# A change to a kernel

A Trainium2 kernel in Tile for eight cores. Each change is traced through the code before it is run; then its result is given, and at the end why.

## The inputs

From the reference program:

~~~python
kernel_name = 'mk_sandwich_d1_jaxref_r4_7a4c79'
_drawn_inputs = setup_float32
def setup_float32(seed: int=0):
    np.random.seed(seed)
    _w = jnp.asarray
    def _L0_attn_setup():
        import jax, jax.numpy as jnp
        import numpy as np
        B, N, D = (8, 256, 256)
        H = 16
        HD = D // H
        key = jax.random.key(0)
        ks = jax.random.split(key, 5)
        s = 0.02
        return {'x': jax.random.normal(ks[0], (B, N, D), dtype=jnp.float32), 'w_attn': jax.random.normal(ks[1], (D, 3 * D), dtype=jnp.float32) * s, 'b_attn': jnp.zeros((3 * D,), dtype=jnp.float32), 'w_proj': jax.random.normal(ks[2], (D, D), dtype=jnp.float32) * s, 'b_proj': jnp.zeros((D,), dtype=jnp.float32)}
    _L0_attn_in = _L0_attn_setup()
    def _L0_ffn_setup():
        import jax, jax.numpy as jnp
        import numpy as np
        D_IN, D_HID = (256, 1024)
        def _ternary(key, shape):
            return jax.random.randint(key, shape, -1, 2).astype(jnp.float32)
        def _tlin(x, w, s):
            return jnp.einsum('bsi,oi->bso', x, w) * s
        key = jax.random.key(0)
        ks = jax.random.split(key, 12)
        inv = lambda fan: 1.0 / np.sqrt(fan).astype(np.float32)
        return {'x': jax.random.normal(ks[0], (4, 512, D_IN), dtype=jnp.float32), 'w1_w': _ternary(ks[1], (D_HID, D_IN)), 'w1_s': jax.random.uniform(ks[2], (D_HID,), dtype=jnp.float32) * inv(D_IN), 'w2_w': _ternary(ks[3], (D_HID, D_IN)), 'w2_s': jax.random.uniform(ks[4], (D_HID,), dtype=jnp.float32) * inv(D_IN), 'h1_w': _ternary(ks[5], (D_HID, D_HID)), 'h1_s': jax.random.uniform(ks[6], (D_HID,), dtype=jnp.float32) * inv(D_HID), 'h2_w': _ternary(ks[7], (D_HID, D_HID)), 'h2_s': jax.random.uniform(ks[8], (D_HID,), dtype=jnp.float32) * inv(D_HID), 'w3_w': _ternary(ks[9], (D_IN, D_HID)), 'w3_s': jax.random.uniform(ks[10], (D_IN,), dtype=jnp.float32) * inv(D_HID)}
    _L0_ffn_in = _L0_ffn_setup()
    _d = {'L0_attn_x': _L0_attn_in['x'], 'L0_attn_w_attn': _L0_attn_in['w_attn'], 'L0_attn_b_attn': _L0_attn_in['b_attn'], 'L0_attn_w_proj': _L0_attn_in['w_proj'], 'L0_attn_b_proj': _L0_attn_in['b_proj'], 'L0_ffn_w1_w': _L0_ffn_in['w1_w'], 'L0_ffn_w1_s': _L0_ffn_in['w1_s'], 'L0_ffn_w2_w': _L0_ffn_in['w2_w'], 'L0_ffn_w2_s': _L0_ffn_in['w2_s'], 'L0_ffn_h1_w': _L0_ffn_in['h1_w'], 'L0_ffn_h1_s': _L0_ffn_in['h1_s'], 'L0_ffn_h2_w': _L0_ffn_in['h2_w'], 'L0_ffn_h2_s': _L0_ffn_in['h2_s'], 'L0_ffn_w3_w': _L0_ffn_in['w3_w'], 'L0_ffn_w3_s': _L0_ffn_in['w3_s']}
    _x0 = _d['L0_attn_x']
    _d['L0_attn_x'] = jax.random.normal(jax.random.fold_in(jax.random.key(0), 1), (1, 4096, 256), dtype=_x0.dtype)
    del _x0
    return _d
def setup_float32(seed=0):
    import zlib
    import numpy as np
    out = dict(_drawn_inputs(seed))
    spreads = {'L0_attn_b_attn': (0.0, 0.1), 'L0_attn_b_proj': (0.0, 0.1)}
    factors = {}
    for name, (base, spread) in spreads.items():
        noise = np.random.default_rng([zlib.crc32(name.encode()), seed]).standard_normal(out[name].shape)
        drawn = base * np.exp(spread * noise) if base else spread * noise
        out[name] = jnp.asarray(drawn.astype(out[name].dtype))
    for name, factor in factors.items():
        out[name] = (out[name] * factor).astype(out[name].dtype)
    return out
def setup_inputs():
    return {k: jnp.asarray(v).astype(jnp.bfloat16) for k, v in setup_float32(0).items()}
~~~

## The kernel

This version passes the check below.

~~~python
import numpy as np
import ml_dtypes
from contextlib import ExitStack
import concourse.bass as bass
from concourse import mybir
BF = mybir.dt.bfloat16
F32 = mybir.dt.float32
ACT = mybir.ActivationFunctionType
ALU = mybir.AluOpType
ENG = mybir.EngineType
CORES = ("core_a", "core_b", "hbm")
GROUPS = [list(range(8))]
D = 256
EPS = 1e-5
CHUNKS = [(0, 256), (256, 384), (384, 512)]
BUDGET = 2048
SAFE_SCORE = 60.0
SAFE_ROW = (SAFE_SCORE * 4.0 / 257.0) ** 2 / 16.0
END = "end"
def input_shard_spec():
    return {
        "L0_ffn_w1_w": (CORES, None),
        "L0_ffn_w2_w": (CORES, None),
        "L0_ffn_h1_w": (CORES, None),
        "L0_ffn_h2_w": (CORES, None),
        "L0_ffn_w3_w": (None, CORES),
        "L0_ffn_w1_s": (CORES,),
        "L0_ffn_w2_s": (CORES,),
        "L0_ffn_h1_s": (CORES,),
        "L0_ffn_h2_s": (CORES,),
    }
def _masks():
    k = np.arange(128)[:, None]
    jj = np.arange(16)[None, :]
    return np.stack([(k <= 8 * jj + r) for r in range(8)]).astype(ml_dtypes.bfloat16)
def _slack():
    return (8 * np.arange(128)[:, None] + 7 - np.arange(1032)[None, :]).astype(np.float32)
def _banks(c0, c1):
    total = sum(c1 - max(c0, 16 * kb) for kb in range(32) if 16 * kb < c1)
    nb = -(-total // 512)
    w = -(-total // (nb * 16)) * 16
    out, cur, fill = [], [], 0
    d0, d1 = c0 // 16, c1 // 16
    for kb in ([0] + list(range(max(d0, 1), d1)) + list(range(1, d0))):
        lo = max(c0, 16 * kb)
        while lo < c1:
            n = min(c1 - lo, w - fill)
            cur.append((kb, lo, n, fill))
            fill += n
            lo += n
            if fill == w:
                out.append((cur, fill))
                cur, fill = [], 0
    if cur:
        out.append((cur, fill))
    return out
def kernel(tc, ins, outs):
    nc = tc.nc
    x = ins["L0_attn_x"]
    out = outs[0]
    pid = nc.sync.partition_id()
    iddram = nc.inline_tensor(np.eye(128).astype(ml_dtypes.bfloat16), name="kident")
    mdram = nc.inline_tensor(_masks(), name="kmasks")
    bdram = nc.inline_tensor(np.kron(np.eye(8), np.ones((16, 16))).astype(ml_dtypes.bfloat16), name="kblk")
    fdram = nc.inline_tensor(_slack(), name="kslack")
    with ExitStack() as es:
        P1 = es.enter_context(tc.tile_pool(name="persist", bufs=1))
        PW = es.enter_context(tc.tile_pool(name="work", bufs=3))
        PP = es.enter_context(tc.tile_pool(name="probs", bufs=6))
        SP = es.enter_context(tc.tile_pool(name="psS", bufs=3, space=bass.MemoryType.PSUM))
        OP = es.enter_context(tc.tile_pool(name="psO", bufs=1, space=bass.MemoryType.PSUM))
        MP = es.enter_context(tc.tile_pool(name="psM", bufs=1, space=bass.MemoryType.PSUM))
        e0 = ExitStack()
        P0 = e0.enter_context(tc.tile_pool(name="early", bufs=1))
        def st(nm="s"):
            return SP.tile([128, 2, 512], F32, tag="s", name=nm)
        def mt(nm):
            return MP.tile([128, 512], F32, tag="m", name=nm)[:]
        def ot():
            return OP.tile([128, 512], F32, tag="po", name="po")
        xkv = P0.tile([128, 4, D], BF, name="xkv")
        nc.sync.dma_start(out=xkv[:], in_=x[0].rearrange("(c t p) d -> c p t d", c=8, p=128)[bass.ds(pid, 1)].rearrange("o p t d -> (o p) t d"))
        xq = P1.tile([128, 4, D], BF, name="xq")
        nc.sync.dma_start(out=xq[:], in_=x[0].rearrange("(t p r) d -> r p t d", r=8, p=128)[bass.ds(pid, 1)].rearrange("o p t d -> (o p) t d"))
        dmask = P1.tile([128, 16], BF, name="dmask")
        nc.sync.dma_start(out=dmask[:], in_=mdram[bass.ds(pid, 1)].rearrange("o p f -> (o p) f"))
        wa = P0.tile([128, 2, 768], BF, name="wa")
        nc.scalar.dma_start(out=wa[:], in_=ins["L0_attn_w_attn"][:, :].rearrange("(c p) f -> p c f", p=128))
        ba = P0.tile([1, 768], BF, name="ba")
        nc.scalar.dma_start(out=ba[:], in_=ins["L0_attn_b_attn"][:].unsqueeze(0))
        ident = P1.tile([128, 128], BF, name="ident")
        nc.scalar.dma_start(out=ident[:], in_=iddram[:, :])
        blk = P0.tile([128, 128], BF, name="blk")
        nc.scalar.dma_start(out=blk[:], in_=bdram[:, :])
        wraw = P0.tile([128, 2816], BF, name="wraw")
        nc.sync.dma_start(out=wraw[:, 0:256], in_=ins["L0_ffn_w1_w"][:, :])
        nc.sync.dma_start(out=wraw[:, 256:512], in_=ins["L0_ffn_w2_w"][:, :])
        nc.sync.dma_start(out=wraw[:, 512:1536], in_=ins["L0_ffn_h1_w"][:, :])
        nc.sync.dma_start(out=wraw[:, 1536:2560], in_=ins["L0_ffn_h2_w"][:, :])
        nc.sync.dma_start(out=wraw[:, 2560:2816].rearrange("p (a i) -> p a i", a=2), in_=ins["L0_ffn_w3_w"][:, :].rearrange("(a p) i -> p a i", p=128))
        wp = P1.tile([128, 4, D], BF, name="wp")
        scol = P0.tile([128, 6], BF, name="scol")
        scf = P0.tile([128, 6], F32, name="scf")
        diag = P0.tile([128, 6, 128], BF, name="diag")
        vaug = [P1.tile([128, 32, 8, 32], BF, name=f"vaug{o}") for o in range(2)]
        qT = P1.tile([128, 4, 512], BF, name="qT")
        kown = P0.tile([128, 4, 512], BF, name="kown")
        vown = P0.tile([128, 2, 4, 128], BF, name="vown")
        wown = P0.tile([128, 2816], BF, name="wown")
        kall = P1.tile([128, 4, 8, 512], BF, name="kall")
        vall = [P0.tile([128, 8, 512], BF, name=f"vall{o}") for o in range(2)]
        wall = P1.tile([128, 8, 2816], BF, name="wall")
        two_ones = float(np.array([0x3F803F80], np.uint32).view(np.float32)[0])
        def ln_stats(src_list):
            n = len(src_list)
            st6 = PW.tile([128, n, 6], F32, tag="st6", name="st6")
            mv = PW.tile([128, n, 2], F32, tag="mv", name="mv")
            for i, s in enumerate(src_list):
                nc.vector.bn_stats(st6[:, i, :], s)
            for i, s in enumerate(src_list):
                nc.vector.bn_aggr(mv[:, i, :], st6[:, i, :])
            ve = PW.tile([128, n], F32, tag="ve", name="ve")
            nc.vector.tensor_scalar(ve[:], mv[:, :, 1], EPS, None, ALU.add)
            rs = PW.tile([128, n], F32, tag="rs", name="rs")
            nc.gpsimd.tensor_tensor(rs[:], ve[:], mhalf[:, 0:n], op=ALU.pow)
            return mv, rs
        def normalize(dst, src, mv, rs, t, eng=None):
            (eng or nc.vector).tensor_scalar(dst, src, mv[:, t, 0:1], rs[:, t:t + 1], ALU.subtract, ALU.mult)
        mhalf = P1.tile([128, 8], F32, name="mhalf")
        ones = P1.tile([1, 128], BF, name="ones")
        warm = P1.tile([128, 128], BF, name="warm")
        wqk = P0.tile([128, 2, 2, 16, 32], BF, name="wqk")
        brow = P0.tile([1, 2, 16, 32], BF, name="brow")
        bcol = P0.tile([128, 2, 4], F32, name="bcol")
        onec = P0.tile([128, 1], BF, name="onec")
        bq4 = P0.tile([128, 4], F32, name="bq4")
        flag = P0.tile([1, 1], mybir.dt.int32, name="flag")
        xT = {}
        def spin(n, late=False):
            if n == 0:
                return
            pw = ot()[:] if late else mt("spin")
            for _ in range(n):
                nc.tensor.matmul(pw[:, 0:128], lhsT=warm[:], rhs=warm[:], start=True, stop=True)
        xnt = {}
        def norm(nm, src, mv, rs):
            xnt[nm] = []
            for t in range(4):
                xn = PW.tile([128, D], BF, tag="xn", name="xn", bufs=4)
                normalize(xn[:], src[:, t, :], mv, rs, t)
                xnt[nm].append(xn)
        def trans(nm, h, eng):
            if h == 0:
                xT[nm] = P0.tile([128, 2, 512], BF, name="xT_" + nm)
            ps = st()
            pt = ps[:].rearrange("p a b -> p (a b)").bitcast(BF)
            for i in range(2):
                for c in range(2):
                    nc.tensor.transpose(pt[:, 256 * i + 128 * c:256 * i + 128 * c + 128], xnt[nm][2 * h + i][:, 128 * c:128 * c + 128], ident[:])
            o_ = xT[nm][:, :, 256 * h:256 * h + 256].rearrange("p c (i f) -> p i c f", i=2)
            i_ = pt[:, 0:512].rearrange("p (i c f) -> p i c f", i=2, c=2)
            if eng == "s":
                nc.scalar.copy(o_, i_)
            else:
                nc.vector.tensor_copy(o_, i_)
        def qk(which, nm, Q, dst, eng):
            ps = st()
            for h in range(2):
                for c in range(2):
                    nc.tensor.matmul(ps[:, 0, 256 * h:256 * h + 256], lhsT=wqk[:, which, c, 4 * Q:4 * Q + 4, :].rearrange("p h d -> p (h d)"), rhs=xT[nm][:, c, 256 * h:256 * h + 256], start=(c == 0), stop=(c == 1))
            b = bcol[:, which, Q:Q + 1]
            if which == 0 and eng == "v":
                nc.vector.tensor_scalar(dst, ps[:, 0, :], b, 0.25, ALU.add, ALU.mult)
            elif which == 0:
                nc.scalar.activation(dst, ps[:, 0, :], ACT.Identity, bias=bq4[:, Q:Q + 1], scale=0.25)
            elif eng == "v":
                nc.vector.tensor_scalar(dst, ps[:, 0, :], b, None, ALU.add)
            else:
                nc.scalar.activation(dst, ps[:, 0, :], ACT.Identity, bias=b)
        def vproj(tt):
            ps = st()
            for i in range(2):
                t = 2 * tt + i
                for c in range(2):
                    nc.tensor.matmul(ps[:, i, 0:256], lhsT=xT["kv"][:, c, 128 * t:128 * t + 128], rhs=wa[:, c, 512:768], start=(c == 0), stop=False)
                nc.tensor.matmul(ps[:, i, 0:256], lhsT=ones[:, 0:128], rhs=ba[:, 512:768], start=False, stop=True)
            (nc.vector.tensor_copy if tt else nc.scalar.copy)(vown[:, :, 2 * tt:2 * tt + 2, :].rearrange("p o t f -> p t o f"), ps[:, :, 0:256].rearrange("p t (o f) -> p t o f", o=2))
        with tc.manual_schedule(engines={ENG.PE, ENG.Activation, ENG.DVE, ENG.Pool}):
            nc.vector.memset(warm[:], 0.0)
            nc.vector.memset(ones[:], 1.0)
            nc.vector.memset(mhalf[:], -0.5)
            nc.vector.memset(onec[:], 1.0)
            nc.vector.memset(brow[:], 0.0)
            nc.vector.memset(brow[:, 1, :, 16:17], 1.0)
            nc.gpsimd.memset(wqk[:], 0.0)
            for o in range(2):
                nc.gpsimd.memset(vaug[o][:].rearrange("p k h d -> p (k h) d")[:, :, 16:32].bitcast(F32), two_ones)
            spin(38)
            nc.scalar.copy(brow[:, :, :, 0:16], ba[:, 0:512].rearrange("p (t h d) -> p t h d", t=2, d=16))
            for c in range(2):
                nc.scalar.copy(wqk[:, :, c, :, 0:16], wa[:, c, 0:512].rearrange("p (t h d) -> p t h d", t=2, d=16))
            pg = ot()[:].rearrange("p (a b) -> p a b", a=2)
            for which in range(2):
                for o in range(2):
                    f0 = 256 * which + 128 * o
                    dst = pg[:, which, 128 * o:128 * o + 128]
                    for c in range(2):
                        nc.tensor.matmul(dst, lhsT=wa[:, c, f0:f0 + 128], rhs=wa[:, c, f0:f0 + 128], start=(c == 0), stop=False)
                    nc.tensor.matmul(dst, lhsT=ba[:, f0:f0 + 128], rhs=ba[:, f0:f0 + 128], start=False, stop=True)
            pb = st()
            for which in range(2):
                for Q in range(4):
                    nc.tensor.matmul(pb[:, 0, 4 * which + Q:4 * which + Q + 1], lhsT=brow[:, which, 4 * Q:4 * Q + 4, :].rearrange("p h d -> p (h d)"), rhs=ones[:, 0:1], start=True, stop=True)
            nc.scalar.copy(bcol[:].rearrange("p w q -> p (w q)"), pb[:, 0, 0:8])
            nc.scalar.mul(bq4[:], pb[:, 0, 0:4], 0.25)
            spin(18)
            mvk, rsk = ln_stats([xkv[:, t, :] for t in range(4)])
            mvq, rsq = ln_stats([xq[:, t, :] for t in range(4)])
            norm("kv", xkv, mvk, rsk)
            trans("kv", 0, "s")
            spin(6)
            trans("kv", 1, "s")
            spin(9)
            norm("q", xq, mvq, rsq)
            qk(1, "kv", 0, kown[:, 0, :], "s")
            gq = P0.tile([128, 256], F32, name="gq")
            nc.vector.tensor_tensor(gq[:].rearrange("p (o f) -> p o f", o=2), pg[:, 0, 0:256].rearrange("p (o f) -> p o f", o=2), blk[:].unsqueeze(1).broadcast_to([128, 2, 128]), op=ALU.mult)
            gg = P0.tile([128, 256], F32, name="gg")
            nc.vector.tensor_tensor(gg[:], gq[:], pg[:, 1, 0:256], op=ALU.mult)
            gr = P0.tile([128, 2], F32, name="gr")
            nc.vector.tensor_reduce(gr[:], gg[:].rearrange("p (o f) -> p o f", o=2), axis=mybir.AxisListType.X, op=ALU.add)
            okf = P0.tile([128, 2], BF, name="okf")
            nc.vector.tensor_scalar(okf[:], gr[:], SAFE_ROW, None, ALU.is_le)
            trans("q", 0, "s")
            vproj(0)
            trans("q", 1, "v")
            vproj(1)
            pf = st()
            for o in range(2):
                nc.tensor.matmul(pf[0:1, 0, 0:1], lhsT=okf[:, o:o + 1], rhs=onec[:], start=(o == 0), stop=(o == 1))
            nc.vector.tensor_copy(flag[:], pf[0:1, 0, 0:1])
            qk(0, "q", 0, qT[:, 0, :], "v")
            qk(1, "kv", 1, kown[:, 1, :], "v")
            qk(0, "q", 1, qT[:, 1, :], "s")
            qk(1, "kv", 2, kown[:, 2, :], "v")
            qk(0, "q", 2, qT[:, 2, :], "s")
            nsafe = nc.values_load(flag[0:1, 0:1], min_val=0, max_val=256)
            qk(1, "kv", 3, kown[:, 3, :], "v")
            qk(0, "q", 3, qT[:, 3, :], "s")
        order = [("k", 0), ("v", 0), ("k", 1), ("k", 2), ("v", 1), ("k", 3)]
        with tc.collective(replica_groups=GROUPS, shared_outs=[kall[:]] + [t[:] for t in vall], sems=6) as cc:
            for i, (nm, a) in enumerate(order):
                dst = kall[:, a] if nm == "k" else vall[a][:]
                src = kown[:, a, :] if nm == "k" else vown[:, a, :, :].rearrange("p a f -> p (a f)")
                cc.remote_dma_broadcast_einops(dst, src, remote_sem=cc.sems[i], repeat="R p f -> S p R f")
            for i, (nm, a) in enumerate(order):
                cc.wait_inc(cc.sems[i], 16, acquire=[kall[:, a] if nm == "k" else vall[a][:]])
        with tc.If(nsafe < 256, preferred_fallthrough_block=False):
            slack = wqk[:].rearrange("p a c h d -> p (a c h d)").bitcast(F32)
            pen = wown[:, 0:2048].bitcast(F32)
            sm = xT["kv"][:].rearrange("p c f -> p (c f)").bitcast(F32)
            mneg = xT["q"][:, 0, 0:128]
            mx = PW.tile([128, 8], F32, tag="mx", name="mx", bufs=1)
            mm1 = PW.tile([128, 1], F32, tag="mm1", name="mm1", bufs=1)
            rowm = PW.tile([128, 4], F32, tag="rowm", name="rowm", bufs=1)
            nc.vector.memset(rowm[:], 0.0)
            for p in range(4):
                nc.vector.memset(rowm[32 * p:32 * p + 32, p:p + 1], 1.0)
            qz = [xT["q"][:, 1, 128 * p:128 * p + 128] for p in range(4)]
            tcol = PW.tile([128, 4], F32, tag="tcol", name="tcol", bufs=1)
            nc.sync.dma_start(out=slack, in_=fdram[:, bass.ds(7 - pid, 1024)])
            for t in range(4):
                nc.vector.memset(tcol[:, t:t + 1], 1024.0 * t)
            nc.vector.memset(mneg, 0.0)
            qv = qT[:].rearrange("p q (t f) -> p (q t) f", t=4)
            with tc.For_i(0, 4, 1) as Q:
                with tc.For_i(0, 4, 1) as t:
                    qd = qv[:, bass.ds(4 * Q + t, 1), :].rearrange("p o f -> p (o f)")
                    for p in range(4):
                        nc.vector.tensor_scalar(qz[p], qd, rowm[:, p:p + 1], None, ALU.mult)
                    for g in range(4):
                        nc.vector.tensor_scalar(pen, slack, tcol[:, bass.ds(t, 1)], -1024.0 * g, ALU.add, ALU.add)
                        nc.vector.tensor_scalar(pen, pen, 0.0, 1e30, ALU.min, ALU.mult)
                        for p in range(4):
                            ps = st()
                            for i in range(2):
                                nc.tensor.matmul(ps[:, i, :], lhsT=qz[p], rhs=kall[:, bass.ds(Q, 1), 2 * g + i, :].rearrange("p o f -> p (o f)"), start=True, stop=True)
                            for i in range(2):
                                nc.vector.tensor_tensor(sm, ps[:, i, :], pen[:, 512 * i:512 * i + 512], op=ALU.add)
                                nc.vector.tensor_reduce(mx[:, 4 + i:5 + i], sm, axis=mybir.AxisListType.X, op=ALU.max)
                            if g == 0:
                                nc.vector.tensor_tensor(mx[:, p:p + 1], mx[:, 4:5], mx[:, 5:6], op=ALU.max)
                            else:
                                nc.vector.tensor_tensor(mx[:, 6:7], mx[:, 4:5], mx[:, 5:6], op=ALU.max)
                                nc.vector.tensor_tensor(mx[:, p:p + 1], mx[:, p:p + 1], mx[:, 6:7], op=ALU.max)
                    for p in range(4):
                        nc.vector.tensor_scalar(mneg[:, 32 * p + 16:32 * p + 17], mx[:, p:p + 1], -1.0, None, ALU.mult)
                    ps = st()
                    pt = ps[:].rearrange("p a b -> p (a b)").bitcast(BF)
                    nc.tensor.transpose(pt[:, 0:128], mneg, ident[:])
                    nc.vector.tensor_tensor(qd, qd, pt[:, 0:128], op=ALU.add)
        nc.gpsimd.memset(wp[:], 0.0)
        for p in range(4):
            nc.sync.dma_start(out=wp[32 * p:32 * p + 16, :, :], in_=ins["L0_attn_w_proj"][:, :].rearrange("(q p d) f -> p d q f", p=4, d=16)[p])
        nc.sync.dma_start(out=wp[16:17, 0, :], in_=ins["L0_attn_b_proj"][:].unsqueeze(0))
        for i, nm in enumerate(["w1_s", "w2_s", "h1_s", "h2_s"]):
            nc.sync.dma_start(out=scol[:, i:i + 1], in_=ins["L0_ffn_" + nm][:].unsqueeze(1), allow_slow_non_contiguous=True)
        nc.sync.dma_start(out=scol[:, 4:6], in_=ins["L0_ffn_w3_s"][:].rearrange("(a p) -> p a", p=128), allow_slow_non_contiguous=True)
        def vcopy(o, r0, r1):
            nc.vector.tensor_copy(vaug[o][:, 4 * r0:4 * r1, :, 0:16], vall[o][:, r0:r1, :].rearrange("p r (t h d) -> p (r t) h d", h=8, d=16))
        def setup():
            nc.vector.tensor_copy(scf[:], scol[:])
            nc.vector.tensor_scalar(scf[:, 1:2], scf[:, 1:2], 0.5, None, ALU.mult)
            for i in range(6):
                nc.vector.tensor_scalar(diag[:, i, :], ident[:], scf[:, i:i + 1], None, ALU.mult)
            kind = [0] * 2 + [1] * 2 + [2] * 8 + [3] * 8 + [4, 5]
            for g in range(0, 22, 4):
                n = min(4, 22 - g)
                pt = mt("wt")
                for i in range(g, g + n):
                    nc.tensor.matmul(pt[:, 128 * (i - g):128 * (i - g) + 128], lhsT=wraw[:, 128 * i:128 * i + 128], rhs=diag[:, kind[i], :], start=True, stop=True)
                nc.vector.tensor_copy(wown[:, 128 * g:128 * g + 128 * n], pt[:, 0:128 * n])
                yield END
            for r in range(0, 4, 2):
                vcopy(1, r, r + 2)
                yield END
            for o in range(2):
                for r in (4, 6):
                    vcopy(o, r, r + 2)
                    yield END
        shuf = [16 + (i % 16) for i in range(32)]
        x1 = P1.tile([128, 4, D], F32, name="x1")
        aT = [P1.tile([128, 4, c1 - c0], BF, name=f"aT{i}") for i, (c0, c1) in enumerate(CHUNKS)]
        ofin = P1.tile([128, 4, D], BF, name="ofin")
        class Tl:
            pass
        def make_tiles(ci):
            c0, c1 = CHUNKS[ci]
            banks = _banks(c0, c1)
            ts = []
            for Q in range(4):
                for bi, (pieces, w) in enumerate(banks):
                    for pp in range(2):
                        t = Tl()
                        t.ci, t.Q, t.pieces, t.w, t.pp, t.kend = ci, Q, pieces, w, pp, banks[-1][0][-1][0]
                        t.first = bi == 0 and pp == 0
                        t.last = bi == len(banks) - 1 and pp == 1
                        ts.append(t)
            return ts
        po_of = {}
        later = []
        def emit_S(t):
            t.s = st()
            for (kb, lo, n, off) in t.pieces:
                for i in range(2):
                    p = 2 * t.pp + i
                    nc.tensor.matmul(
                        t.s[:, i, off:off + n],
                        lhsT=kall[32 * p:32 * p + 32, t.Q, kb // 4, 128 * (kb % 4):128 * (kb % 4) + 128],
                        rhs=qT[32 * p:32 * p + 32, t.Q, lo:lo + n],
                        start=True, stop=True, tile_position=(32 * p, 0))
        def emit_E(t):
            t.pr = PP.tile([128, 2, 512], BF, tag="pr", name="pr")
            nc.scalar.activation(t.pr[:, :, 0:t.w], t.s[:, :, 0:t.w], ACT.Exp)
            for (kb, lo, n, off) in t.pieces:
                a, b = max(lo, 16 * kb), min(lo + n, 16 * kb + 16)
                if a < b:
                    v = t.pr[:, :, off + a - lo:off + b - lo]
                    nc.vector.tensor_tensor(v, v, dmask[:, a - 16 * kb:b - 16 * kb].unsqueeze(1).broadcast_to([128, 2, b - a]), op=ALU.mult)
        def emit_PV(t):
            c0, c1 = CHUNKS[t.ci]
            w = c1 - c0
            if t.first:
                po_of[t.Q] = ot()
            po = po_of[t.Q]
            for (kb, lo, n, off) in t.pieces:
                for i in range(2):
                    p = 2 * t.pp + i
                    nc.tensor.matmul(
                        po[32 * p:32 * p + 32, lo - c0:lo - c0 + n],
                        lhsT=vaug[t.Q // 2][:, kb, 4 * (t.Q % 2) + p, :],
                        rhs=t.pr[:, i, off:off + n],
                        start=(kb == 0), stop=(kb == t.kend), tile_position=(0, 32 * p))
            if t.last:
                oc = PW.tile([128, 256], F32, tag="oc", name="oc", bufs=2)
                nc.vector.tensor_copy(oc[:, 0:w], po[:, 0:w])
                rb = PW.tile([128, 256], F32, tag="rb", name="rb", bufs=2)
                nc.vector.stream_shuffle(rb[:, 0:w], oc[:, 0:w], shuf)
                def scale(a, b):
                    nc.vector.reciprocal(rb[:, a:b], rb[:, a:b])
                    nc.vector.tensor_tensor(aT[t.ci][:, t.Q, a:b], oc[:, a:b], rb[:, a:b], op=ALU.mult)
                if t.ci == len(CHUNKS) - 1 and t.Q == 3:
                    scale(0, w)
                else:
                    later.extend(lambda a=a: scale(a, a + 128) for a in range(0, w, 128))
        def ffn(ci, last):
            c0, c1 = CHUNKS[ci]
            w = c1 - c0
            nt, t0 = w // 128, c0 // 128
            def bank(nm):
                return st(nm)[:, 0, :] if last or tail else mt(nm)
            def mm(dst, lhsT, rhs, k, n):
                nc.tensor.matmul(dst, lhsT=lhsT, rhs=rhs, start=(k == 0), stop=(k == n - 1))
            ysb = None if last else PL.tile([128, nt, D], F32, tag=f"z{ci}", name="ysb", bufs=1)
            if not last:
                for _ in range(w // 128 + 1):
                    yield -2
            py = bank("py")
            for t in range(nt):
                for Q in range(4):
                    if last and Q == 3:
                        yield -4
                    yield 256
                    mm(py[:, 256 * t:256 * t + 256], aT[ci][:, Q, 128 * t:128 * t + 128], wp[:, Q, :], Q, 4)
            if last:
                ysb = py[:, 0:256 * nt].rearrange("p (t f) -> p t f", t=nt)
            else:
                nc.vector.tensor_copy(ysb[:, 0:nt, :], py[:, 0:256 * nt].rearrange("p (t f) -> p t f", t=nt))
                yield END
            mv, rs = ln_stats([ysb[:, t, :] for t in range(nt)])
            yield -6 if last else -2
            eng = nc.vector if last else nc.gpsimd
            for t in range(nt):
                yn = PW.tile([128, D], F32, tag="yn", name="yn", bufs=2)
                if last:
                    nc.vector.tensor_scalar(yn[:], ysb[:, t, :], mv[:, t, 0:1], None, ALU.subtract)
                    nc.vector.scalar_tensor_tensor(x1[:, t0 + t, :], yn[:], rs[:, t:t + 1], xq[:, t0 + t, :], ALU.mult, ALU.add)
                else:
                    normalize(yn[:], ysb[:, t, :], mv, rs, t, eng)
                    eng.tensor_tensor(x1[:, t0 + t, :], yn[:], xq[:, t0 + t, :], op=ALU.add)
                if t < nt - 1:
                    yield -2
            mv, rs = ln_stats([x1[:, t0 + t, :] for t in range(nt)])
            yield -9 if last else -2
            x2T = PL.tile([128, 2, w], BF, name=f"x2T{ci}")
            xns = []
            for t in range(nt):
                xn = PW.tile([128, D], BF, tag="xn", name="xn", bufs=4)
                normalize(xn[:], x1[:, t0 + t, :], mv, rs, t, eng)
                xns.append(xn)
            if not last:
                yield -2
                yield -3
            pt = bank("pt").bitcast(BF)
            for t in range(nt):
                for c in range(2):
                    yield 128
                    nc.tensor.transpose(pt[:, w * c + 128 * t:w * c + 128 * t + 128], xns[t][:, 128 * c:128 * c + 128], ident[:])
            nc.vector.tensor_copy(x2T[:], pt[:, 0:2 * w].rearrange("p (c f) -> p c f", c=2))
            yield -1 if last else END
            if last:
                hts = [PP.tile([128, 8, w], BF, tag="pr", name=f"hl{i}") for i in range(3)]
            else:
                hts = [PL.tile([128, 8, w], BF, tag=f"h{ci}", bufs=3, name=f"h{ci}_{i}") for i in range(2)]
            h0 = hts[1]
            if last:
                for R0 in range(0, 8, 2):
                    pu = bank("pu")
                    g = PW.tile([128, 2, w], F32, tag="gg", name="g", bufs=3)
                    for r in range(2):
                        for i in range(2):
                            o = (2 * i + r) * w
                            for c in range(2):
                                yield w
                                mm(pu[:, o:o + w], wall[:, R0 + r, 256 * i + 128 * c:256 * i + 128 * c + 128], x2T[:, c, :], c, 2)
                    u = pu.rearrange("p (i r f) -> p i r f", i=2, r=2)
                    nc.scalar.activation(g[:], u[:, 0], ACT.Tanh, scale=0.5)
                    v = PW.tile([128, 2, w], BF, tag="vv", name="v", bufs=3)
                    nc.scalar.copy(v[:], u[:, 1])
                    gb = PW.tile([128, 2, w], BF, tag="gb", name="gb", bufs=2)
                    nc.vector.scalar_tensor_tensor(gb[:], g[:], 1.0, u[:, 0], ALU.add, ALU.mult)
                    nc.vector.tensor_tensor(h0[:, R0:R0 + 2, :], gb[:], v[:], op=ALU.mult)
                yield -5
            else:
                g = hts[0]
                rpb = 512 // w
                nr = rpb // 2
                pre = PL.tile([128, 8, 2, w], BF, name=f"pre{ci}")
                def tanh(R):
                    nc.scalar.activation(g[:, R:R + nr, :], pre[:, R:R + nr, 0, :], ACT.Tanh, scale=0.5)
                def gate(R):
                    v = slice(R, R + nr)
                    nc.vector.scalar_tensor_tensor(pre[:, v, 0, :], g[:, v, :], 1.0, pre[:, v, 0, :], ALU.add, ALU.mult)
                    nc.vector.tensor_tensor(h0[:, v, :], pre[:, v, 0, :], pre[:, v, 1, :], op=ALU.mult)
                for R0 in range(0, 8, nr):
                    if R0 >= 2 * nr:
                        tanh(R0 - 2 * nr)
                    if R0 >= 3 * nr:
                        gate(R0 - 3 * nr)
                    pu = bank("pu")
                    for r in range(nr):
                        for i in range(2):
                            o = (2 * r + i) * w
                            for c in range(2):
                                yield w
                                mm(pu[:, o:o + w], wall[:, R0 + r, 256 * i + 128 * c:256 * i + 128 * c + 128], x2T[:, c, :], c, 2)
                    nc.vector.tensor_copy(pre[:, R0:R0 + nr, :, :].rearrange("p r i f -> p (r i f)"), pu)
                    yield END
                tanh(8 - 2 * nr)
                gate(8 - 3 * nr)
                yield -2
                tanh(8 - nr)
                gate(8 - 2 * nr)
                yield -2
                gate(8 - nr)
                yield -2
            src = h0
            for li in range(2):
                if last:
                    dst = hts[2 - 2 * li]
                    for R0 in range(0, 8, 2):
                        ph = bank("ph")
                        for R in range(R0, R0 + 2):
                            for k in range(8):
                                b = 512 + 1024 * li + 128 * k
                                yield w
                                mm(ph[:, w * (R - R0):w * (R - R0) + w], wall[:, R, b:b + 128], src[:, k, :], k, 8)
                        nc.scalar.activation(dst[:, R0:R0 + 2, :], ph[:, 0:2 * w].rearrange("p (r f) -> p r f", r=2), ACT.Gelu)
                        yield END
                else:
                    dst = PL.tile([128, 8, w], BF, tag=f"h{ci}", bufs=3, name=f"h{li + 1}_{ci}")
                    prh = pre[:].rearrange("p r i f -> p (r i f)").rearrange("p (l r f) -> p l r f", l=2, r=8)[:, li]
                    kept = 0
                    for R0 in range(0, 8, rpb):
                        ph = bank("ph")
                        for r in range(rpb):
                            R = R0 + r
                            for k in range(8):
                                b = 512 + 1024 * li + 128 * k
                                yield w
                                mm(ph[:, r * w:r * w + w], wall[:, R, b:b + 128], src[:, k, :], k, 8)
                        if tail:
                            if kept:
                                nc.scalar.activation(dst[:, 0:kept], prh[:, 0:kept], ACT.Gelu)
                                kept = 0
                            nc.scalar.activation(dst[:, R0:R0 + rpb, :], ph.rearrange("p (r f) -> p r f", r=rpb), ACT.Gelu)
                        else:
                            nc.vector.tensor_copy(prh[:, R0:R0 + rpb, :], ph.rearrange("p (r f) -> p r f", r=rpb))
                            kept = R0 + rpb
                        yield END
                    if kept:
                        nc.scalar.activation(dst[:], prh, ACT.Gelu)
                    yield -7
                src = dst
            z = None if last else PL.tile([128, nt, D], F32, tag=f"z{ci}", name="z", bufs=1)
            pz = bank("pz") if last else mt("pz")
            for t in range(nt):
                for k in range(8):
                    yield 256
                    mm(pz[:, 256 * t:256 * t + 256], src[:, k, 128 * t:128 * t + 128], wall[:, k, 2560:2816], k, 8)
            if last:
                z = pz[:, 0:256 * nt].rearrange("p (t f) -> p t f", t=nt)
            else:
                (nc.scalar.copy if tail else nc.vector.tensor_copy)(z[:, 0:nt, :], pz[:, 0:256 * nt].rearrange("p (t f) -> p t f", t=nt))
                yield END
            mv, rs = ln_stats([z[:, t, :] for t in range(nt)])
            for t in range(nt):
                if not last:
                    yield -1
                zn = PW.tile([128, D], F32, tag="yn", name="zn", bufs=2)
                if last:
                    nc.vector.tensor_scalar(zn[:], z[:, t, :], mv[:, t, 0:1], None, ALU.subtract)
                    nc.vector.scalar_tensor_tensor(ofin[:, t0 + t, :], zn[:], rs[:, t:t + 1], x1[:, t0 + t, :], ALU.mult, ALU.add)
                else:
                    normalize(zn[:], z[:, t, :], mv, rs, t, eng)
                    eng.tensor_tensor(ofin[:, t0 + t, :], zn[:], x1[:, t0 + t, :], op=ALU.add)
            yield END
        def gather(ci):
            c0, c1 = CHUNKS[ci]
            nt, t0 = (c1 - c0) // 128, c0 // 128
            oall = PL.tile([128, 8, nt, D], BF, name=f"oall{ci}")
            parts = [(0, 64), (64, 128)] if ci == len(CHUNKS) - 1 else [(0, 128)]
            with tc.collective(replica_groups=GROUPS, shared_outs=[oall[:]], sems=len(parts)) as cc:
                for i, (a, b) in enumerate(parts):
                    cc.remote_dma_broadcast_einops(oall[a:b].rearrange("p r t d -> p r (t d)"), ofin[a:b, t0:t0 + nt, :].rearrange("p t d -> p (t d)"), remote_sem=cc.sems[i], repeat="R p f -> S p R f")
                for i, (a, b) in enumerate(parts):
                    cc.wait_inc(cc.sems[i], 16, acquire=[oall[a:b]])
            for a, b in parts:
                for t in range(nt):
                    (nc.scalar if a else nc.sync).dma_start(out=out[0].rearrange("(t p r) d -> t p r d", p=128, r=8)[t0 + t, a:b], in_=oall[a:b, :, t, :])
        tail = []
        tiles = []
        for ci in range(len(CHUNKS)):
            tiles += make_tiles(ci)
        n = len(tiles)
        queue = [[None, setup(), 0]]
        done = []
        def advance(e, budget, pe):
            while True:
                if e[2]:
                    if not pe:
                        return "blocked", budget
                    if budget < e[2]:
                        return "spent", budget
                    budget -= e[2]
                    e[2] = 0
                try:
                    r = next(e[1])
                except StopIteration:
                    done.append(e[0])
                    queue.remove(e)
                    return "done", budget
                if r is END:
                    return "end", budget
                if r <= 0:
                    return -r, budget
                e[2] = r
        def keep_clock(n):
            if n:
                sp = mt("hold")
                for _ in range(n):
                    nc.tensor.matmul(sp, lhsT=warm[:], rhs=wall[:, 0, 0:512], start=True, stop=True)
        def run_bg(budget):
            pe, idle = True, 0
            for e in list(queue):
                r, budget = advance(e, budget, pe)
                if r in ("end", "spent"):
                    pe = False
                elif r not in ("done", "blocked"):
                    idle = max(idle, r)
            if pe or idle >= 7:
                keep_clock(min(idle, int(budget) // 512 if idle < 7 else 10))
        def step(j):
            emit_E(tiles[j])
            emit_E(tiles[j + 1])
            for f in later[:1]:
                f()
            del later[:1]
            if j + 2 < n:
                emit_S(tiles[j + 2])
                emit_S(tiles[j + 3])
            if j >= 2:
                emit_PV(tiles[j - 2])
                emit_PV(tiles[j - 1])
                if tiles[j - 1].last and tiles[j - 1].Q == 3:
                    ci = tiles[j - 1].ci
                    queue.append([ci, ffn(ci, False), 0])
            if 4 <= j < n - 2:
                run_bg(BUDGET if j < n - 4 else BUDGET // 2)
        MANUAL = {ENG.PE, ENG.Activation, ENG.DVE}
        j = 0
        with tc.manual_schedule(engines=MANUAL):
            emit_S(tiles[0])
            emit_S(tiles[1])
            vcopy(0, 0, 2)
            vcopy(0, 2, 4)
            while queue:
                step(j)
                j += 2
        with tc.collective(replica_groups=GROUPS, shared_outs=[wall[:]], sems=1) as cc:
            cc.remote_dma_broadcast_einops(wall[:], wown[:], remote_sem=cc.sems[0], repeat="R p f -> S p R f")
            cc.wait_inc(cc.sems[0], 16, acquire=[wall[:]])
        e0.close()
        PL = es.enter_context(tc.tile_pool(name="late", bufs=1, reuse_waits="tile"))
        with tc.manual_schedule(engines=MANUAL):
            while j < n:
                step(j)
                j += 2
            emit_PV(tiles[n - 2])
            emit_PV(tiles[n - 1])
            tail.append(True)
            fill = queue[0] if queue else None
            e = [len(CHUNKS) - 1, ffn(len(CHUNKS) - 1, True), 0]
            queue.append(e)
            while e in queue:
                r, _ = advance(e, 1e9, True)
                if r == "done":
                    break
                n512 = 0 if r == "end" else r
                left = 512 * n512
                while fill in queue:
                    f, left = advance(fill, left, n512 > 0)
                    if f != "end" or left < 512:
                        break
                spin(int(left) // 128, True)
            while queue:
                run_bg(1e9)
        for ci in range(len(CHUNKS)):
            gather(ci)
~~~

## The check

Each version is built for the chip and then run in the instruction-level simulator with its race detector on. The run must end, and the outputs must be finite and agree with the reference within bounds. A version can fail by a data race, a semaphore race, a deadlock, NaN or inf, wrong values, a read of memory that it has not written, or a refusal by the build. The simulator fills memory that was never written with NaN and refuses most reads of bytes that still belong to an earlier tile. Tile gives a tile its slot at its first write; tiles of one tag take their slots in the order in which the code first writes them, while other ready work may be reordered; a deadlock over slots is found when the kernel is built.

## Change 1, to the kernel above

~~~diff
--- before.py
+++ after.py
@@ -17,6 +17,8 @@
 SAFE_SCORE = 60.0
 SAFE_ROW = (SAFE_SCORE * 4.0 / 257.0) ** 2 / 16.0
 END = "end"
+HOLD = "hold"
+LOCK = "lock"
 def input_shard_spec():
     return {
         "L0_ffn_w1_w": (CORES, None),
@@ -405,6 +407,8 @@
             if not last:
                 for _ in range(w // 128 + 1):
                     yield -2
+            if not last:
+                yield LOCK
             py = bank("py")
             for t in range(nt):
                 for Q in range(4):
@@ -441,6 +445,8 @@
             if not last:
                 yield -2
                 yield -3
+            if not last:
+                yield LOCK
             pt = bank("pt").bitcast(BF)
             for t in range(nt):
                 for c in range(2):
@@ -487,6 +493,7 @@
                         tanh(R0 - 2 * nr)
                     if R0 >= 3 * nr:
                         gate(R0 - 3 * nr)
+                    yield LOCK
                     pu = bank("pu")
                     for r in range(nr):
                         for i in range(2):
@@ -522,6 +529,7 @@
                     prh = pre[:].rearrange("p r i f -> p (r i f)").rearrange("p (l r f) -> p l r f", l=2, r=8)[:, li]
                     kept = 0
                     for R0 in range(0, 8, rpb):
+                        yield LOCK
                         ph = bank("ph")
                         for r in range(rpb):
                             R = R0 + r
@@ -538,11 +546,20 @@
                             nc.vector.tensor_copy(prh[:, R0:R0 + rpb, :], ph.rearrange("p (r f) -> p r f", r=rpb))
                             kept = R0 + rpb
                         yield END
-                    if kept:
+                    if (ci, li) == (0, 1):
+                        held.append((dst, prh))
+                        while held:
+                            yield HOLD
+                    elif kept:
+                        for d, p in held:
+                            nc.scalar.activation(d[:], p, ACT.Gelu)
+                        held.clear()
                         nc.scalar.activation(dst[:], prh, ACT.Gelu)
                     yield -7
                 src = dst
             z = None if last else PL.tile([128, nt, D], F32, tag=f"z{ci}", name="z", bufs=1)
+            if not last:
+                yield LOCK
             pz = bank("pz") if last else mt("pz")
             for t in range(nt):
                 for k in range(8):
@@ -579,6 +596,8 @@
                 for t in range(nt):
                     (nc.scalar if a else nc.sync).dma_start(out=out[0].rearrange("(t p r) d -> t p r d", p=128, r=8)[t0 + t, a:b], in_=oall[a:b, :, t, :])
         tail = []
+        held = []
+        owner = [None]
         tiles = []
         for ci in range(len(CHUNKS)):
             tiles += make_tiles(ci)
@@ -587,7 +606,14 @@
         done = []
         def advance(e, budget, pe):
             while True:
-                if e[2]:
+                if e[2] is LOCK:
+                    if not pe:
+                        return "blocked", budget
+                    if owner[0] is not None:
+                        return HOLD, budget
+                    owner[0] = e
+                    e[2] = 0
+                elif e[2]:
                     if not pe:
                         return "blocked", budget
                     if budget < e[2]:
@@ -600,8 +626,13 @@
                     done.append(e[0])
                     queue.remove(e)
                     return "done", budget
-                if r is END:
-                    return "end", budget
+                if r is LOCK:
+                    e[2] = LOCK
+                    continue
+                if r is END or r is HOLD:
+                    if r is END and owner[0] is e:
+                        owner[0] = None
+                    return r, budget
                 if r <= 0:
                     return -r, budget
                 e[2] = r
@@ -612,13 +643,13 @@
                     nc.tensor.matmul(sp, lhsT=warm[:], rhs=wall[:, 0, 0:512], start=True, stop=True)
         def run_bg(budget):
             pe, idle = True, 0
-            for e in list(queue):
+            for e in sorted(queue, key=lambda e: e is not owner[0]):
                 r, budget = advance(e, budget, pe)
                 if r in ("end", "spent"):
                     pe = False
-                elif r not in ("done", "blocked"):
+                elif r not in ("done", "blocked", HOLD):
                     idle = max(idle, r)
-            if pe or idle >= 7:
+            if pe and owner[0] is None:
                 keep_clock(min(idle, int(budget) // 512 if idle < 7 else 10))
         def step(j):
             emit_E(tiles[j])
@@ -659,7 +690,7 @@
             emit_PV(tiles[n - 2])
             emit_PV(tiles[n - 1])
             tail.append(True)
-            fill = queue[0] if queue else None
+            fill = list(queue)
             e = [len(CHUNKS) - 1, ffn(len(CHUNKS) - 1, True), 0]
             queue.append(e)
             while e in queue:
@@ -668,10 +699,12 @@
                     break
                 n512 = 0 if r == "end" else r
                 left = 512 * n512
-                while fill in queue:
-                    f, left = advance(fill, left, n512 > 0)
-                    if f != "end" or left < 512:
-                        break
+                pe = n512 > 0
+                for f in fill:
+                    while f in queue:
+                        k, left = advance(f, left, pe)
+                        if k != "end" or left < 512:
+                            break
                 spin(int(left) // 128, True)
             while queue:
                 run_bg(1e9)
~~~

### Trace

1. The diff, in order.
 - Two string sentinels, `HOLD` and `LOCK`.
 - `yield LOCK` before `py`, `pt`, each `pu`, each `ph` and `pz` of a non-last `ffn`. These are the tag `m` tiles (PSUM, `bufs=1`), or tag `s` once `tail` is set.
 - Chunk 0's second Gelu is parked in `held` and issued by chunk 1.
 - `held` and `owner` are new lists.
 - `advance` takes and releases the lock.
 - `run_bg` puts the owner first, and the condition for `keep_clock` changes.
 - The tail's `fill` becomes the whole queue.
 - No shape, semaphore or pool changes.

2. Names and scopes. `held`, `owner` and `tail` are locals of `kernel`, assigned before any generator runs. `for d, p in held` binds names that `ffn` uses nowhere else. `e[2] is LOCK` is tested before the numeric branch, and after taking the lock `e[2] = 0` falls through to `next(e[1])`. `if r is LOCK: ... continue` comes before `r <= 0`, so no string reaches the comparison. Nothing breaks in plain Python.

3. Do the last chunk's generators meet a lock? The two loop `yield LOCK` lines sit in the `else` branches of `if last`, and the other three are under `if not last`. The last chunk uses `st` only, so it never owns the lock.

4. Tile counts. Chunk 0 has 2176 columns in 5 banks, giving 40 tiles. Chunk 1 has 2624 in 6, giving 48. Chunk 2 has 3648 in 8, giving 64. So n = 152. `ffn(0)` joins at j=40 and `ffn(1)` at j=88. `run_bg` has 2048 up to j=146, 1024 at j=148, and does not run at j=150.

5. `setup()` ends each advance with END; `owner[0] is e` is false, so nothing is released. At its end `pe` is true with idle 0, and `keep_clock(0)` emits nothing, so `wall` is not read before its collective.

6. `ffn(0)`, w=256.
 - j=40, 42, 44: idle yields.
 - j=46: lock taken, eight 256-column matmuls use 2048 exactly, copy, END, lock released.
 - j=48 to 56: statistics and normalisation.
 - j=58: transposes and END.
 - j=60 to 74: eight `pu` groups of 1024, one END each.
 - j=76, 78, 80: the last tanh and gate calls.
 - j=82 to 96: layer 0, four groups of 4096, two steps each. At the first of each pair "spent" leaves `owner` set; at the second END clears it.
 
 `ffn(1)` gives -2 at 88 and 90, then is "blocked" until 96 because `pe` is false.

7. Can two `m` tiles be open at once? At j=98 `ffn(0)` issues its Gelu and gives -7, with no owner. `ffn(1)` takes the lock for `py`, uses 1024 and ends. At j=100 `ffn(0)` takes it for layer 1. While it is "spent", `ffn(1)` only reaches its statistics, and by 108 waits at the LOCK of `pt`. `keep_clock` needs `pe and owner[0] is None`, so its own `m` tile never lands inside an open group. That line closes it: the single slot never waits on a matmul queued behind it.

8. The park. Layer 1 of chunk 0 ends at j=114. At j=116 `held.append((dst, prh))` runs and it gives HOLD, after the lock was released by the last END. Could `ffn(1)` then need the lock forever? It is free: `pt` at 116, four `pu` groups at 118 to 124, gates at 126 to 130, layer 0 at 132 to 138 (two groups of 4096). At j=140 `kept` is 8 and `tail` is still empty, so `elif kept` is entered, issues chunk 0's Gelu and clears `held`.

9. The danger is `tail` becoming true first: then `kept` would be 0 in layer 0 and the park endless. By the count above, layer 0 of chunk 1 closes at j=140, before the tail after j=150. The margin is five steps, and it is fixed when the program is built, not by chip timing.

10. Data of the park. `prh` is the second half of chunk 0's `pre`, all eight rows copied (`kept` = 8). No later line writes `pre` of chunk 0. `dst` is the fourth tile of tag `h0` with `bufs=3`; its first write comes at j=140, when `g`, last read by the gate at j=80, is free. Chunk 1 has its own tag `h1`. The first reader of `dst` is `pz`, at j=146, later on PE and dependent on that Gelu. Shapes are [128,8,256] on both sides. ACT reads and writes SBUF here, which is legal.

11. j=142: `ffn(0)` leaves the loop and gives -7; `ffn(1)` locks layer 1 and spends 2048. j=144: the owner goes first and ends, `kept` = 4; `ffn(0)` waits at the `pz` LOCK because `pe` is false. j=146: `ffn(0)` takes it, eight of sixteen matmuls. j=148: four more. `ffn(1)` stays blocked at its second `ph`.

12. Tail with `fill` = both. The last chunk gives 4, left 2048: `ffn(0)` runs its four remaining matmuls (1024), copies `z` on ACT, ends with 1024 left, takes statistics, gives -1. `ffn(1)` now finds no owner and opens `ph` in tag `s`, spending 1024. Next gives 6, left 3072: `ffn(0)` does t=0 and gives -1; `ffn(1)` finishes its 3072, the `if kept` Gelu covers rows 0 to 3, the direct one rows 4 to 7, END. `kept` is 0 in a case where `held` is already empty, so skipping `elif` loses nothing.

13. Slots of `s` in the tail: `py` and one `ph` are open together, the third is free. `ph` closes before the last chunk's `pt` is written, so later `pu` tiles have released slots. PE has no wait on work queued behind it.

14. Gives 9: `ffn(0)` finishes and leaves; `ffn(1)` gives 7. Gives 1: `ffn(1)` locks `pz`, two of eight matmuls. Gives 5: the other six, copy, END, statistics. The following ENDs pass `pe` false, and `ffn(1)` finishes with no PE work. Every inner `while f in queue` breaks on a result other than "end" or on `left < 512`. The queue empties.

15. Small tiles across these interleavings. `mv` and `rs` (3 bufs): chunk 0's z statistics live across one statistics pair of the last chunk and one more, so three are live at most. `yn` (2 bufs): each `zn` is consumed by the next Pool instruction, and its inputs come from earlier DVE work. No cycle appears.

16. Every layer's values are the same operations on the same operands; only order moved, and Tile orders the accesses it sees. `ofin` is complete for all three chunks before `gather`. The riskiest new access is the deferred Gelu writing chunk 0's `dst`, closed by `for d, p in held` at j=140, ahead of `pz` at j=146 and of `tail.append(True)`. The forecast is a pass, with residual doubt about slot waits in the tail.

Verdict before the run: it passes the check (chance of passing: 91 in 100).

### Result

The version passed the check.

## Why change 1 passed

A near version deadlocked:

~~~text
concourse.bass_interp.DeadlockException: Deadlock detected!
Tile hold_4561 (needed by I-4562, InstMatmult from kernel.py::621) is waiting for a slot of tag 'm' of pool 'psM' (bufs=1); all of that tag's slots are held by ph_4544.
If the tiles on a line above must be live at the same time, raise bufs= for their tag or give some of them another tag.
Core 0, ins I-4563, InstMatmult from kernel.py::621 deadlocked waiting for instruction I-4562, InstMatmult from kernel.py::621 to start in instruction I-4563
Core 0, ins I-4564, InstMatmult from kernel.py::621 deadlocked waiting for instruction I-4563, InstMatmult from kernel.py::621 to start in instruction I-4564
[cut]
~~~

From that version to this one (the hunks that bear on the fault; 6 others are left out):

~~~diff
--- before.py
+++ after.py
@@ -524,4 +530,5 @@
                     kept = 0
                     for R0 in range(0, 8, rpb):
+                        yield LOCK
                         ph = bank("ph")
                         for r in range(rpb):
@@ -552,4 +559,6 @@
                 src = dst
             z = None if last else PL.tile([128, nt, D], F32, tag=f"z{ci}", name="z", bufs=1)
+            if not last:
+                yield LOCK
             pz = bank("pz") if last else mt("pz")
             for t in range(nt):
@@ -597,5 +607,12 @@
         def advance(e, budget, pe):
             while True:
-                if e[2]:
+                if e[2] is LOCK:
+                    if not pe:
+                        return "blocked", budget
+                    if owner[0] is not None:
+                        return HOLD, budget
+                    owner[0] = e
+                    e[2] = 0
+                elif e[2]:
                     if not pe:
                         return "blocked", budget
@@ -610,5 +627,10 @@
                     queue.remove(e)
                     return "done", budget
+                if r is LOCK:
+                    e[2] = LOCK
+                    continue
                 if r is END or r is HOLD:
+                    if r is END and owner[0] is e:
+                        owner[0] = None
                     return r, budget
                 if r <= 0:
@@ -628,5 +650,5 @@
                 elif r not in ("done", "blocked", HOLD):
                     idle = max(idle, r)
-            if pe or idle >= 7:
+            if pe and owner[0] is None:
                 keep_clock(min(idle, int(budget) // 512 if idle < 7 else 10))
         def step(j):
~~~

The weak place is tag `m`, which has one slot (`bufs=1`), while parked chunk 0 and chunk 1 now interleave. At j=142 `ffn(0)` leaves the park and gives -7. `ffn(1)` then opens a `ph` of 4096 columns, spends 2048 and stops with half its matmuls unissued.

The near version tests `if pe or idle >= 7:`. There idle 7 lets `keep_clock` write a `hold` tile although "spent" has made `pe` false. `hold` needs the slot, but the matmuls that finish `ph` come later in the same manual PE order. The message says so: the `hold` tile, needed by I-4562, waits for tag `m`, "held by ph_4544". That j=142 is the step is likely, since the message prints no j. Tile finds this while building, so nothing reaches a chip.

Here `if pe and owner[0] is None:` skips `keep_clock`, and `ph` keeps the lock until its END. The lock also guards j=144: without it `ffn(0)`, first in the queue, could open `pz` before `ph` is finished (not run).

The starting kernel also has `pe or idle >= 7`. Timing protected it: at each -7 of chunk 0 chunk 1 finished a group with END, so no `m` tile was left open. The rule, one slot against a fixed PE order, comes from the code and the message.

The trace in hindsight. The forecast was right. Step 7 decided it by quoting the `keep_clock` condition and the lock; step 11 reaches j=142 but does not apply the condition there, where "spent" makes `pe` false and `ffn(1)` owns the lock.

Step 1 is false in "or tag `s` once `tail` is set" as to `pz`: a non-last `pz` is always `mt("pz")`, tag `m`. Step 15 is false in "its inputs come from earlier DVE work": in the tail ACT copies `z`, and Pool writes `rs` with `pow`. Its "each `zn` is consumed by the next Pool instruction" holds for chunks 0 and 1 only; the last chunk writes and reads its `zn` on DVE.

The recount agrees for 40, 48, 64, n = 152, the flush at j=140 and the tail budgets 2048, 3072, 4608, 512 and 2560. Step 16 is false in "only order moved": in the starting kernel chunk 1's layer 1 closed both its groups in the tail, where Gelu reads PSUM directly, while here rows 0 to 3 close at j=144 and are rounded to bf16 in `prh` before their Gelu. Step 16 calls the deferred Gelu riskiest; the near run points at the `hold` tile instead. The pass settles the slot doubt in the tail.

To carry over. When generators that share a one-slot PSUM tag are reordered under a manual PE schedule, list every writer of that tag, filler matmuls included, and check at each step that stops in mid-group that none can be issued before the open group's last matmul.
